# A change to a kernel

A Trainium2 kernel in Tile for eight cores. Each change is traced through the code before it is run; then its result is given, and at the end why.

## The inputs

From the reference program:

~~~python
kernel_name = 'mk_sandwich_d1_jaxref_r4_2120cc'
_drawn_inputs = setup_float32
def setup_float32(seed: int=0):
    np.random.seed(seed)
    _w = jnp.asarray
    def _L0_attn_setup():
        import jax, jax.numpy as jnp
        import numpy as np
        DIM = 512
        HIDDEN = 1024
        BATCH = 4
        SEQ = 512
        key = jax.random.key(0)
        ks = jax.random.split(key, 4)
        scale_in = 1.0 / np.sqrt(DIM)
        scale_out = 1.0 / np.sqrt(HIDDEN)
        return {'x': jax.random.normal(ks[0], (BATCH, SEQ, DIM), dtype=jnp.float32), 'W_in': jax.random.normal(ks[1], (HIDDEN, DIM), dtype=jnp.float32) * scale_in, 'b_in': jnp.zeros((HIDDEN,), dtype=jnp.float32), 'W_out': jax.random.normal(ks[2], (DIM, HIDDEN), dtype=jnp.float32) * scale_out, 'b_out': jnp.zeros((DIM,), dtype=jnp.float32), 'gamma': jnp.ones((HIDDEN,), dtype=jnp.float32), 'beta': jnp.zeros((HIDDEN,), dtype=jnp.float32)}
    _L0_attn_in = _L0_attn_setup()
    def _L0_ffn_setup():
        import jax, jax.numpy as jnp
        import numpy as np
        B, S, H, I = (1, 64, 512, 1536)
        def _quantized_matmul(x, w, scale):
            wq = w.astype(jnp.float8_e4m3fn).astype(x.dtype)
            y = jnp.einsum('bsi,io->bso', x, wq)
            return y * scale
        key = jax.random.key(0)
        ks = jax.random.split(key, 7)
        return {'x': jax.random.normal(ks[0], (B, S, H), dtype=jnp.float32), 'gate_w': jax.random.normal(ks[1], (H, I), dtype=jnp.float32) * 0.02, 'up_w': jax.random.normal(ks[2], (H, I), dtype=jnp.float32) * 0.02, 'down_w': jax.random.normal(ks[3], (I, H), dtype=jnp.float32) * 0.02, 'gate_scale': jax.random.uniform(ks[4], (I,), dtype=jnp.float32, minval=0.5, maxval=1.5), 'up_scale': jax.random.uniform(ks[5], (I,), dtype=jnp.float32, minval=0.5, maxval=1.5), 'down_scale': jax.random.uniform(ks[6], (H,), dtype=jnp.float32, minval=0.5, maxval=1.5)}
    _L0_ffn_in = _L0_ffn_setup()
    _d = {'L0_attn_x': _L0_attn_in['x'], 'L0_attn_W_in': _L0_attn_in['W_in'], 'L0_attn_b_in': _L0_attn_in['b_in'], 'L0_attn_W_out': _L0_attn_in['W_out'], 'L0_attn_b_out': _L0_attn_in['b_out'], 'L0_attn_gamma': _L0_attn_in['gamma'], 'L0_attn_beta': _L0_attn_in['beta'], 'L0_ffn_gate_w': _L0_ffn_in['gate_w'], 'L0_ffn_up_w': _L0_ffn_in['up_w'], 'L0_ffn_down_w': _L0_ffn_in['down_w'], 'L0_ffn_gate_scale': _L0_ffn_in['gate_scale'], 'L0_ffn_up_scale': _L0_ffn_in['up_scale'], 'L0_ffn_down_scale': _L0_ffn_in['down_scale']}
    _x0 = _d['L0_attn_x']
    _d['L0_attn_x'] = jax.random.normal(jax.random.fold_in(jax.random.key(0), 1), (2, 1024, 512), dtype=_x0.dtype)
    del _x0
    return _d
def setup_float32(seed=0):
    import zlib
    import numpy as np
    out = dict(_drawn_inputs(seed))
    spreads = {'L0_attn_b_in': (0.0, 0.1),
     'L0_attn_b_out': (0.0, 0.1),
     'L0_attn_gamma': (1.0, 0.2),
     'L0_attn_beta': (0.0, 0.1)}
    factors = {}
    for name, (base, spread) in spreads.items():
        noise = np.random.default_rng([zlib.crc32(name.encode()), seed]).standard_normal(out[name].shape)
        drawn = base * np.exp(spread * noise) if base else spread * noise
        out[name] = jnp.asarray(drawn.astype(out[name].dtype))
    for name, factor in factors.items():
        out[name] = (out[name] * factor).astype(out[name].dtype)
    return out
def setup_inputs():
    return {k: jnp.asarray(v).astype(jnp.bfloat16) for k, v in setup_float32(0).items()}
~~~

## The kernel

This version passes the check below.

~~~python
import itertools
import numpy as np
import concourse.bass as bass
from concourse import mybir
from concourse.kernels.custom_comms.operand import get_peer_info
from concourse.libnrt import PhysicalAddress, logical_to_physical_core_id
from concourse.masks import make_identity
BF = mybir.dt.bfloat16
F32 = mybir.dt.float32
I32 = mybir.dt.int32
U16 = mybir.dt.uint16
ACT = mybir.ActivationFunctionType
OP = mybir.AluOpType
L = 8
H = L // 2
WARM = 64
TOK = 256
MEET = 4
HALO = WARM + L
HC = HALO // L
T = HALO + TOK
C = TOK // L
CC = C + 1
TC = HC + C
NS = 4
EPS = 1e-5
NQ = 1536
WORDER = (("d", 0), ("g", 0), ("g", 1), ("d", 1), ("g", 2), ("g", 3), ("d", 2), ("u", 0), ("u", 1), ("d", 3), ("u", 2), ("u", 3))
def input_shard_spec():
    return {}
def kernel(tc, ins, outs):
    nc = tc.nc
    x, out = ins["L0_attn_x"], outs[0]
    xf = x[:, :, :].rearrange("b s d -> (b s) d")
    w_in, w_out = ins["L0_attn_W_in"], ins["L0_attn_W_out"]
    pid_sp = nc.sync.partition_id()
    mask_np = np.ones((8, 128), np.float32)
    mask_np[0] = 0.0
    mask_np[4] = 0.0
    mask_dram = nc.inline_tensor(mask_np)
    with tc.tile_pool(name="const", bufs=1) as cp, tc.tile_pool(name="work", bufs=2) as wp, \
            tc.tile_pool(name="psz", bufs=6, space=bass.MemoryType.PSUM) as ppz, \
            tc.tile_pool(name="psb", bufs=2, space=bass.MemoryType.PSUM) as ppb, \
            tc.manual_schedule():
        def psz(shape, dt, nm):
            return ppz.tile(shape, dt, name=nm, tag="z")
        def psb(shape, dt, nm):
            return ppb.tile(shape, dt, name=nm, tag="b")
        winT = [cp.tile([128, 4, 256], BF, name=f"winT{i}") for i in range(4)]
        woT = cp.tile([128, 8, 512], BF, name="woT")
        xt = [cp.tile([128, 512], BF, name=f"xt{i}") for i in range(2)]
        xh = cp.tile([HALO, 512], BF, name="xh")
        def half_rows(v, h):
            return v.rearrange("(c h e) d -> h c e d", h=2, e=H)[h]
        nc.scalar.dma_start_transpose(out=winT[0][:], in_=w_in[:256, :])
        nc.sync.dma_start(out=xt[0][:], in_=half_rows(xf[bass.ds(pid_sp * TOK, TOK), :], 0))
        nc.sync.dma_start(out=xt[1][:], in_=half_rows(xf[bass.ds(pid_sp * TOK, TOK), :], 1))
        hoff = (pid_sp * TOK + (2048 - HALO)) % 2048
        nc.sync.dma_start(out=xh[:], in_=xf[bass.ds(hoff, HALO), :])
        mask = cp.tile([128, 1], F32, name="mask")
        nc.sync.dma_start(out=mask[:], in_=mask_dram[bass.ds(pid_sp, 1), :].rearrange("o p -> p o"))
        for i in range(1, 4):
            nc.sync.dma_start_transpose(out=winT[i][:], in_=w_in[256 * i:256 * i + 256, :])
        nc.sync.dma_start_transpose(out=woT[:], in_=w_out[:, :])
        bout = cp.tile([1, 512], BF, name="bout")
        nc.sync.dma_start(out=bout[:], in_=ins["L0_attn_b_out"][:].rearrange("(o d) -> o d", o=1))
        gw = ins["L0_ffn_gate_w"][:, :].rearrange("(k p) i -> p k i", p=128)
        uw = ins["L0_ffn_up_w"][:, :].rearrange("(k p) i -> p k i", p=128)
        dw = ins["L0_ffn_down_w"][:, :].rearrange("(k p) h -> p k h", p=128)
        raw = {}
        dsc = cp.tile([128, 512], BF, name="dsc")
        for nm, k in WORDER:
            t = cp.tile([128, NQ], BF, name=f"raw{nm}{k}")
            if nm == "d":
                nc.sync.dma_start(out=t[:].rearrange("p (a h) -> p a h", a=3), in_=dw[:, 3 * k:3 * k + 3, :])
            else:
                nc.sync.dma_start(out=t[:], in_=(gw if nm == "g" else uw)[:, k, :])
            raw[nm, k] = t
        nc.sync.dma_start(out=dsc[:], in_=ins["L0_ffn_down_scale"][:].rearrange("(o d) -> o d", o=1).broadcast_to([128, 512]))
        ident = cp.tile([128, 128], BF, name="ident")
        make_identity(nc, ident[:])
        vec = cp.tile([48, 128], BF, name="vec")
        for nm, r0, n in (("L0_attn_gamma", 0, 8), ("L0_attn_b_in", 8, 8), ("L0_attn_beta", 16, 8),
                          ("L0_ffn_gate_scale", 24, 12), ("L0_ffn_up_scale", 36, 12)):
            nc.gpsimd.dma_start(out=vec[r0:r0 + n, :], in_=ins[nm][:].rearrange("(g p) -> g p", p=128))
        zero = cp.tile([128, 512], BF, name="zero")
        nc.vector.memset(zero[:], 0.0)
        stall = cp.tile([128, 9, 9], F32, name="stall")
        nc.vector.memset(stall[:], 0.0)
        nc.vector.memset(stall[:, :, 8:9], 512 * EPS)
        ystall = cp.tile([128, 3, 15], F32, name="ystall")
        nc.vector.memset(ystall[:], 0.0)
        nc.vector.memset(ystall[:, :, 14:15], 512 * EPS)
        mvall = cp.tile([128, 9, 2], F32, name="mvall")
        rsall = cp.tile([128, 9], F32, name="rsall")
        mhalf = cp.tile([128, 1], F32, name="mhalf")
        nc.vector.memset(mhalf[:], -0.5)
        ones = cp.tile([1, 128], BF, name="ones")
        nc.vector.memset(ones[:], 1.0)
        onef = cp.tile([128, 1], F32, name="onef")
        nc.vector.memset(onef[:], 1.0)
        init = cp.tile([128, 2, CC], BF, name="init")
        nc.gpsimd.memset(init[:], 0.0)
        def spin(n, cols=512):
            wu = psz([128, 512], F32, "wu")
            for _ in range(n):
                nc.tensor.matmul(wu[:, :cols], lhsT=zero[:, :128], rhs=zero[:, :cols], start=True, stop=True)
        def stats(src, parts, n):
            nc.vector.bn_stats(out=stall[:parts, n, 0:6], in_=src)
            nc.vector.bn_aggr(out=mvall[:parts, n, :], in_=stall[:parts, n, :])
            nc.gpsimd.tensor_tensor(out=rsall[:parts, n:n + 1], in0=mvall[:parts, n, 1:2], in1=mhalf[:parts, :], op=OP.pow)
        def center(out, src, parts, n):
            nc.vector.tensor_scalar(out=out, in0=src, scalar1=mvall[:parts, n, 0:1], scalar2=rsall[:parts, n:n + 1],
                                    op0=OP.subtract, op1=OP.mult)
        xT = cp.tile([128, 4, T], BF, name="xT")
        xTm = xT[:, :, HALO:].rearrange("p k (c h e) -> p k h c e", h=2, e=H)
        def x_t(n, eng, ps=psb):
            parts = srcs[n][1]
            pt = ps([128, 4, 128], BF, "ptx")
            for k in range(4):
                nc.tensor.transpose(pt[:, k, :parts], xns[n][:parts, k * 128:(k + 1) * 128], ident[:parts, :parts])
            copy = nc.vector.tensor_copy if eng is nc.vector else nc.scalar.copy
            if n < 2:
                copy(xTm[:, :, n, :, :], pt[:].rearrange("p k (c e) -> p k c e", e=H))
            else:
                copy(xT[:, :, :HALO], pt[:, :, :HALO])
        srcs = ((xt[0], 128), (xt[1], 128), (xh, HALO))
        xns = [wp.tile([128, 512], BF, name=f"xn{n}") for n in range(3)]
        def bn(n):
            src, parts = srcs[n]
            nc.vector.bn_stats(out=stall[:parts, n, 0:6], in_=src[:, :])
        def agg(n):
            parts = srcs[n][1]
            nc.vector.bn_aggr(out=mvall[:parts, n, :], in_=stall[:parts, n, :])
            nc.gpsimd.tensor_tensor(out=rsall[:parts, n:n + 1], in0=mvall[:parts, n, 1:2], in1=mhalf[:parts, :], op=OP.pow)
        def norm(n):
            src, parts = srcs[n]
            center(xns[n][:parts, :], src[:, :], parts, n)
        U = [cp.tile([128, 2, T], BF, name=f"U{i}") for i in range(NS)]
        Uv = [u[:].rearrange("p g (c e) -> p g c e", e=L) for u in U]
        pus = {}
        def u_mm(gs, n):
            for g in gs:
                if g not in pus:
                    pus[g] = psz([128, T], F32, "pu")
                pu, u = pus[g], U[g // 2]
                out = pu[:, HALO:].rearrange("p (c h e) -> p h c e", h=2, e=H)[:, n] if n < 2 else pu[:, :HALO]
                rhs = (lambda k: xTm[:, k, n, :, :]) if n < 2 else (lambda k: xT[:, k, :HALO])
                for k in range(4):
                    nc.tensor.matmul(out, lhsT=winT[g // 2][:, k, g % 2 * 128:g % 2 * 128 + 128], rhs=rhs(k), start=(k == 0), stop=(k == 3), skip_group_check=True)
        def u_main(g):
            nc.scalar.activation(U[g // 2][:, g % 2, HALO:], pus[g][:, HALO:], ACT.Identity, bias=bias[:, g:g + 1])
        def u_out(g):
            if g % 2:
                nc.vector.scalar_tensor_tensor(out=U[g // 2][:, g % 2, :], in0=pus[g][:], scalar=bias[:, g:g + 1], in1=inside[:],
                                               op0=OP.add, op1=OP.mult)
            else:
                nc.scalar.activation(U[g // 2][:, g % 2, :HALO], pus[g][:, :HALO], ACT.Identity, scale=mask[:, 0:1], bias=biasm[:, g:g + 1])
                u_main(g)
        spin(12)
        bn(0)
        agg(0)
        bn(1)
        agg(1)
        norm(0)
        bn(2)
        x_t(0, nc.vector, psz)
        agg(2)
        norm(1)
        spin(1)
        u_mm((0, 1), 0)
        x_t(1, nc.scalar, psz)
        norm(2)
        u_mm((2, 3), 0)
        pv = psb([128, 48], BF, "pv")
        nc.tensor.transpose(pv[:], vec[:], ident[:48, :48])
        vT = cp.tile([128, 48], F32, name="vT")
        nc.vector.tensor_copy(vT[:], pv[:])
        bias = cp.tile([128, 8], F32, name="bias")
        nc.vector.tensor_add(bias[:], vT[:, 8:16], vT[:, 16:24])
        biasm = cp.tile([128, 8], F32, name="biasm")
        nc.vector.tensor_scalar(out=biasm[:], in0=bias[:], scalar1=mask[:, 0:1], scalar2=None, op0=OP.mult)
        inside = cp.tile([128, T], BF, name="inside")
        nc.vector.tensor_scalar(out=inside[:], in0=zero[:, :T], scalar1=1.0, scalar2=None, op0=OP.add)
        nc.vector.tensor_scalar(out=inside[:, :HALO], in0=zero[:, :HALO], scalar1=mask[:, 0:1], scalar2=None, op0=OP.add)
        for j in range(2):
            nc.gpsimd.tensor_scalar(out=init[:, j, 0:1], in0=mask[:], scalar1=-1.0, scalar2=1.0, op0=OP.mult, op1=OP.mult)
            nc.gpsimd.tensor_copy(init[:, j, 1:2], mask[:])
        diag = [cp.tile([128, 2, 128], BF, name=f"diag{i}") for i in range(NS)]
        for g in range(8):
            nc.gpsimd.tensor_scalar(out=diag[g // 2][:, g % 2, :], in0=ident[:], scalar1=vT[:, g:g + 1],
                                    scalar2=1.0, op0=OP.mult, op1=OP.mult)
        u_mm((0, 1), 1)
        x_t(2, nc.vector, psz)
        u_mm((2, 3), 1)
        for g in range(4):
            u_mm((g,), 2)
            u_out(g)
        for g in range(4, 8):
            for n in (0, 1, 2):
                u_mm((g,), n)
            u_out(g)
        xc = [cp.tile([128, 512], F32, name=f"xc{h}") for h in range(2)]
        vx1 = cp.tile([128, 2], F32, name="vx1")
        nc.gpsimd.tensor_scalar(out=vx1[:], in0=mvall[:, 0:2, 1], scalar1=1.0, scalar2=1.0, op0=OP.add, op1=OP.mult)
        for h in range(2):
            nc.gpsimd.tensor_scalar(out=xc[h][:], in0=xt[h][:], scalar1=mvall[:, h, 0:1], scalar2=2.0 / 512, op0=OP.subtract, op1=OP.mult)
        def quant(nm, k):
            r = raw[nm, k]
            tag = "d" if nm == "d" else "w"
            m = wp.tile([128, NQ], BF, name="qm" + tag)
            tt = wp.tile([128, NQ], BF, name="qt" + tag)
            yield lambda: nc.vector.tensor_scalar(out=m[:].bitcast(U16), in0=r[:].bitcast(U16), scalar1=0x7F80, scalar2=None, op0=OP.bitwise_and)
            yield lambda: nc.vector.tensor_scalar(out=m[:], in0=m[:], scalar1=2.0 ** -6, scalar2=24.0, op0=OP.max, op1=OP.mult)
            if nm == "d" or (nm, k) == WORDER[-1]:
                nc.gpsimd.tensor_add(tt[:], r[:], m[:])
                nc.gpsimd.tensor_sub(r[:], tt[:], m[:])
            else:
                yield lambda: nc.vector.tensor_add(tt[:], r[:], m[:])
                yield lambda: nc.vector.tensor_sub(r[:], tt[:], m[:])
        wsum = cp.tile([128, 12], F32, name="wsum")
        wmean = cp.tile([128, 12], F32, name="wmean")
        def scale_down(k):
            v = raw["d", k][:].rearrange("p (a h) -> p a h", a=3)
            rows = slice(3 * k, 3 * k + 3)
            for a in range(3):
                yield lambda a=a: nc.vector.tensor_tensor_reduce(out=v[:, a, :], in0=v[:, a, :], in1=dsc[:], scale=1.0, scalar=0.0,
                                                                 op0=OP.mult, op1=OP.add, accum_out=wsum[:, 3 * k + a:3 * k + a + 1])
            yield lambda: nc.vector.tensor_scalar(out=wmean[:, rows], in0=wsum[:, rows], scalar1=1.0 / 512, scalar2=None, op0=OP.mult)
            def shifted():
                for a in range(3):
                    nc.vector.tensor_scalar(out=v[:, a, :], in0=v[:, a, :], scalar1=wmean[:, 3 * k + a:3 * k + a + 1], scalar2=None,
                                            op0=OP.subtract)
            yield shifted
        def dve_work():
            todo = [quant(nm, k) for nm, k in WORDER] + [scale_down(k) for k in range(4)]
            active = []
            while todo or active:
                if todo and len(active) < 2:
                    active.append(todo.pop(0))
                q = active.pop(0)
                op = next(q, None)
                if op:
                    yield op
                    active.append(q)
        st0 = [cp.tile([128, 2, CC], BF, name=f"st{i}") for i in range(NS)]
        S = [[cp.tile([128, 2, CC, H], BF, name=f"S{h}_{i}") for i in range(NS)] for h in range(2)]
        AHEAD = 2
        def run(steps, after=None):
            zs = {}
            def prefill(n):
                if n < len(steps):
                    i, c0, cols, e, _, _ = steps[n]
                    zs[n] = psz([128, 2, CC], F32, "z")
                    nc.tensor.matmul(zs[n][:, :, :cols], lhsT=ident[:], rhs=Uv[i][:, :, c0:c0 + cols, e], start=True, stop=False,
                                     skip_group_check=True)
            for n in range(AHEAD):
                prefill(n)
            for n, (i, c0, cols, e, src, dst) in enumerate(steps):
                z = zs.pop(n)
                for j in range(2):
                    nc.tensor.matmul(z[:, j, :cols], lhsT=diag[i][:, j, :], rhs=src(j), start=False, stop=True, skip_group_check=True)
                nc.scalar.activation(dst, z[:, :, :cols], ACT.Tanh)
                prefill(n + AHEAD)
                if after:
                    after(n)
        def main_pass(lo, first):
            steps = []
            for t in range(L):
                h, e = divmod(t, H)
                for i in range(NS):
                    if e:
                        src = (lambda j, i=i, h=h, e=e: S[h][i][:, j, lo:, e - 1])
                    elif h:
                        src = (lambda j, i=i: S[0][i][:, j, lo:, H - 1])
                    else:
                        src = (lambda j, i=i: first(i, j))
                    steps.append((i, WARM // L + lo, CC - lo, t, src, S[h][i][:, :, lo:, e]))
            return steps
        pys = [None, None]
        HALVES = (slice(0, 256), slice(256, 512))
        def y_bias(h):
            nc.tensor.matmul(pys[h][:], lhsT=ones[:], rhs=bout[:], start=True, stop=False, skip_group_check=True)
        def y_mm(h, g, a=slice(0, 512)):
            nc.tensor.matmul(pys[h][:, a], lhsT=S[h][g // 2][:, g % 2, 1:, :], rhs=woT[:, g, a], start=False, stop=(g == 7),
                             skip_group_check=True)
        steps = []
        cur = [init for _ in range(NS)]
        early = [cp.tile([128, 2, CC], BF, name=f"early{i}") for i in range(NS)]
        for k in range(WARM):
            for i in range(NS):
                nt = st0[i] if k == WARM - 1 else early[i] if k == WARM - L + MEET else wp.tile([128, 2, CC], BF, name=f"s{i}")
                steps.append((i, k // L, CC, k % L, (lambda j, t=cur[i]: t[:, j, :]), nt[:]))
                cur[i] = nt
        steps += main_pass(0, lambda i, j: st0[i][:, j, :])
        recv = [nc.dram_tensor(f"recv{n}", [8, 128, w], BF) for n, w in enumerate((512, 256, 256))]
        work = dve_work()
        def filler(n):
            k, i = divmod(n, NS)
            if i == NS - 1:
                if 2 <= k < WARM - 2:
                    op = next(work, None)
                    if op:
                        op()
            if k == WARM + MEET:
                meet(i)
            if k == WARM + MEET + 1 and i == 0:
                edge_sum()
            if k == WARM + MEET + 2 and i == NS - 1:
                edge_up()
            if k in (WARM + 1, WARM + 2) and i == 1:
                h = k - WARM - 1
                pys[h] = psb([128, 512], F32, "py")
                y_bias(h)
            if k in (WARM + 5, WARM + 6) and i == 1:
                y_mm(0, k - WARM - 5)
        apart = cp.tile([128, NS, 2, C], BF, name="apart")
        edge = cp.tile([128, 1], F32, name="edge")
        flag0 = cp.tile([1, 1], F32, name="flag0")
        def meet(i):
            nc.vector.tensor_tensor(out=apart[:, i], in0=early[i][:, :, 1:], in1=S[MEET // H][i][:, :, :C, MEET % H], op=OP.not_equal)
        def edge_sum():
            nc.vector.tensor_reduce(out=edge[:], in_=apart[:].rearrange("p i g c -> p (i g c)"), axis=mybir.AxisListType.X, op=OP.add)
        def edge_up():
            pe = psz([1, 1], F32, "pe")
            nc.tensor.matmul(pe[:], lhsT=onef[:], rhs=edge[:], start=True, stop=True)
            nc.vector.tensor_copy(flag0[:], pe[:])
        run(steps, filler)
        unmet = nc.alloc_registers("unmet")
        for r in unmet:
            nc.reg_load(r, flag0[:].bitcast(I32))
        D = cp.tile([128, NS, 2, C], BF, name="D")
        flag = cp.tile([1, 1], F32, name="flag")
        dabs = cp.tile([128, NS * 2 * C], BF, name="dabs")
        dsum = cp.tile([128, 1], F32, name="dsum")
        def differ(i, c0):
            nc.gpsimd.tensor_sub(D[:, i, :, c0:], st0[i][:, :, 1 + c0:], S[1][i][:, :, c0:C, H - 1])
        def flag_sum():
            nc.scalar.activation(dabs[:], D[:].rearrange("p i g c -> p (i g c)"), ACT.Abs, accum_out=dsum[:])
        def flag_up():
            pf = psz([1, 1], F32, "pf")
            nc.tensor.matmul(pf[:], lhsT=dsum[:], rhs=onef[:], start=True, stop=True)
            nc.scalar.copy(flag[:], pf[:])
        warm = cp.tile([128, 1], F32, name="warm")
        nc.scalar.activation(warm[:], mhalf[:], ACT.Silu)
        for a in HALVES:
            for g in range(2, 8):
                y_mm(0, g, a)
        for g in range(8):
            y_mm(1, g)
        res = [cp.tile([128, w], BF, name=f"res{n}") for n, w in enumerate((512, 256, 256))]
        x1 = [cp.tile([128, 512], F32, name=f"x1{i}") for i in range(2)]
        f = [cp.tile([128, 12, 128], BF, name=f"f{h}") for h in range(2)]
        hT = [[cp.tile([128, 2, 128], BF, name=f"hT{h}_{a}") for a in range(2)] for h in range(2)]
        hn = [[cp.tile([128, 256], BF, name=f"hn{h}_{a}") for a in range(2)] for h in range(2)]
        cov = cp.tile([128, 2], F32, name="cov")
        cov2 = cp.tile([128, 2, 2], F32, name="cov2")
        junk = cp.tile([128, 512], BF, name="junk")
        v2 = cp.tile([128, 2], F32, name="v2")
        mr = cp.tile([128, 2], F32, name="mr")
        m2 = cp.tile([128, 2], F32, name="m2")
        r2 = cp.tile([128, 2], F32, name="r2")
        def mid(h):
            n = 3 + h
            one = slice(h, h + 1)
            r, my = rsall[:, n:n + 1], mvall[:, n, 0:1]
            def covar(k):
                a = HALVES[k]
                nc.vector.tensor_tensor_reduce(out=junk[:, a], in0=pys[h][:, a], in1=xc[h][:, a], scale=1.0, scalar=0.0, op0=OP.mult,
                                               op1=OP.add, accum_out=cov2[:, h, k:k + 1])
            nc.vector.bn_stats(out=ystall[:, h, 0:6], in_=pys[h][:, HALVES[0]])
            covar(0)
            nc.vector.bn_stats(out=ystall[:, h, 6:12], in_=pys[h][:, HALVES[1]])
            nc.vector.bn_aggr(out=mvall[:, n, :], in_=ystall[:, h, :])
            nc.gpsimd.tensor_tensor(out=r, in0=mvall[:, n, 1:2], in1=mhalf[:], op=OP.pow)
            yield
            nc.gpsimd.tensor_tensor(out=mr[:, one], in0=my, in1=r, op=OP.mult)
            covar(1)
            nc.vector.tensor_tensor(out=cov[:, one], in0=cov2[:, h, 0:1], in1=cov2[:, h, 1:2], op=OP.add)
            yield
            nc.vector.scalar_tensor_tensor(out=v2[:, one], in0=r, scalar=-EPS, in1=cov[:, one], op0=OP.mult, op1=OP.add)
            nc.vector.tensor_scalar(out=m2[:, one], in0=my, scalar1=r, scalar2=mvall[:, h, 0:1], op0=OP.mult, op1=OP.add)
            nc.vector.tensor_scalar(out=v2[:, one], in0=v2[:, one], scalar1=r, scalar2=vx1[:, one], op0=OP.mult, op1=OP.add)
            nc.gpsimd.tensor_tensor(out=r2[:, one], in0=v2[:, one], in1=mhalf[:], op=OP.pow)
            for a in HALVES:
                if h:
                    yield
                nc.vector.scalar_tensor_tensor(out=x1[h][:, a], in0=pys[h][:, a], scalar=r, in1=xt[h][:, a], op0=OP.mult, op1=OP.add)
            yield
            for a in range(2):
                if h and a:
                    yield
                nc.vector.tensor_scalar(out=hn[h][a][:], in0=x1[h][:, 256 * a:256 * a + 256], scalar1=m2[:, one], scalar2=r2[:, one],
                                        op0=OP.subtract, op1=OP.mult)
            yield
            for a in range(2):
                pt = psz([128, 2, 128], BF, "pth")
                for k in range(2):
                    nc.tensor.transpose(pt[:, k, :], hn[h][a][:, k * 128:(k + 1) * 128], ident[:])
                (nc.vector.tensor_copy if a and h else nc.scalar.copy)(hT[h][a][:], pt[:])
        def shift(h):
            nc.gpsimd.tensor_scalar(out=x1[h][:], in0=x1[h][:], scalar1=mr[:, h:h + 1], scalar2=1.0, op0=OP.subtract, op1=OP.mult)
        def again(n):
            for _ in range(n):
                for i in range(NS):
                    nc.vector.tensor_copy(st0[i][:, :, 1:], S[1][i][:, :, :C, H - 1])
                run(main_pass(1, lambda i, j: st0[i][:, j, 1:]))
        def recheck():
            for i in range(NS):
                differ(i, 1)
            flag_sum()
            flag_up()
            return nc.values_load(flag[:].bitcast(I32), min_val=0, max_val=0x7FFFFFFF) > 0
        def from_the_start():
            pid = nc.partition_id()
            for i in range(NS):
                nc.vector.memset(S[1][i][:, :, 0, H - 1], 0.0)
            with tc.For_i(0, pid % 4 + 1) as b:
                rows = xf[bass.ds((pid // 4) * 1024 + b * TOK, TOK), :]
                for h in range(2):
                    nc.sync.dma_start(out=xt[h][:], in_=half_rows(rows, h))
                for h in range(2):
                    bn(h)
                    agg(h)
                    norm(h)
                    x_t(h, nc.scalar, psz)
                pus.clear()
                for g in range(8):
                    u_mm((g,), 0)
                    u_mm((g,), 1)
                    u_main(g)
                with tc.For_i(0, C) as _:
                    again(1)
                for i in range(NS):
                    nc.vector.tensor_copy(S[1][i][:, :, 0, H - 1], S[1][i][:, :, C, H - 1])
        first, other = mid(0), mid(1)
        for _ in range(3):
            next(first)
        with tc.If(nc.snap(unmet, donate=True, min_val=0, max_val=0x7FFFFFFF) > 0):
            for i in range(NS):
                differ(i, 0)
            again(1)
            with tc.If(recheck()):
                again(4)
                with tc.If(recheck()):
                    from_the_start()
            for h in range(2):
                y_bias(h)
                for g in range(8):
                    y_mm(h, g)
            redo = mid(0)
            for _ in range(3):
                next(redo)
        next(first)
        next(other)
        spin(4)
        next(first, None)
        next(other)
        def gate_up(h, j):
            pgu = psz([128, 2, 128], F32, "pgu")
            for a, nm in enumerate(("g", "u")):
                for k in range(4):
                    nc.tensor.matmul(pgu[:, a, :], lhsT=raw[nm, k][:, j * 128:(j + 1) * 128], rhs=hT[h][k // 2][:, k % 2, :],
                                     start=(k == 0), stop=(k == 3))
            sg = wp.tile([128, 128], BF, name="sg", bufs=4)
            nc.scalar.activation(sg[:], pgu[:, 0, :], ACT.Silu, scale=vT[:, 24 + j:25 + j])
            nc.vector.scalar_tensor_tensor(out=f[h][:, j, :], in0=pgu[:, 1, :], scalar=vT[:, 36 + j:37 + j], in1=sg[:],
                                           op0=OP.mult, op1=OP.mult)
        def down(h, a=slice(0, 512)):
            pd = psb([128, 512], F32, "pd")
            for k in range(12):
                lo = (k % 3) * 512
                nc.tensor.matmul(pd[:, a], lhsT=f[h][:, k, :], rhs=raw["d", k // 3][:, lo + a.start:lo + a.stop],
                                 start=(k == 0), stop=(k == 11))
            return pd
        def last(h, pds):
            for k, (pd, a) in enumerate(zip(pds, HALVES)):
                nc.vector.scalar_tensor_tensor(out=res[1 + k][:] if h else res[0][:, a], in0=pd[:, a], scalar=rsall[:, 7 + h:8 + h], in1=x1[h][:, a],
                                               op0=OP.mult, op1=OP.add)
        of = out[:, :, :].rearrange("b s d -> (b s) d").rearrange("(r c h e) d -> h c e r d", r=8, h=2, e=H)
        ob = out[:, :, :].rearrange("b s d -> (b s) d").rearrange("(c h e) d -> h c (e d)", h=2, e=H)
        of1 = out[:, :, :].rearrange("b s d -> (b s) d").rearrange("(c h e) d -> h c e d", h=2, e=H)[1]
        pieces = ((0, slice(0, 512)), (1, HALVES[0]), (1, HALVES[1]))
        def gather(cc, ns):
            engines = [mybir.EngineType.Pool, mybir.EngineType.SP] + ([mybir.EngineType.Activation] if len(ns) > 1 else [])
            for arm in tc.SwitchCoreId(engines):
                rank = arm.logical % 8
                pa = [PhysicalAddress.from_phys(logical_to_physical_core_id(arm.logical - rank + r, arm.node_id_4), node_id=arm.node_id_4)
                      for r in range(8)]
                for n in ns:
                    h, a = pieces[n]
                    if rank:
                        to = get_peer_info(arm.pa, pa[0])
                        cc.remote_dma(recv[n][rank], res[n][:], remote_sem=cc.sems[n], pid=to.peer_pid,
                                      routing_id=to.peer_routing_id, dma_engine_mask=to.peer_dma_mask)
                    else:
                        if n == ns[0]:
                            cc.wait_entry_barrier(synchronizes=[recv[n][:] for n in ns])
                            for m in ns:
                                (nc.scalar if m == 2 else nc.sync).dma_start(out=of[pieces[m][0], :, :, 0, pieces[m][1]], in_=res[m][:])
                        links = sum(bin(get_peer_info(pa[r], pa[0]).peer_dma_mask).count("1") for r in range(1, 8))
                        cc.wait_inc(cc.sems[n], links, acquire=[recv[n][:]])
                        if n == 0:
                            for lo, hi in ((1, 4), (4, 8)):
                                nc.sync.dma_start(out=ob[0, lo * C:hi * C, :], in_=recv[0][lo:hi].rearrange("r (c e) d -> (r c) (e d)", e=H))
                        else:
                            (nc.scalar if n == 2 else nc.sync).dma_start(out=of1[C:, :, a], in_=recv[n][1:].rearrange("r (c e) d -> (r c) e d", e=H))
        with tc.collective(replica_groups=[list(range(8))], shared_outs=[r[:] for r in recv], sems=3) as cc:
            for j in range(12):
                gate_up(0, j)
                if j < 5 or j == 8:
                    next(other, None)
                else:
                    for op in itertools.islice(work, 3):
                        op()
            for op in work:
                op()
            shift(0)
            shift(1)
            for j in range(2):
                gate_up(1, j)
            pd = down(0)
            for j in range(2, 12):
                gate_up(1, j)
                if j == 3:
                    stats(pd[:], 128, 7)
                if j == 5:
                    last(0, (pd, pd))
            gather(cc, (0,))
            pds = []
            for k, a in enumerate(HALVES):
                pds.append(down(1, a))
                nc.vector.bn_stats(out=ystall[:, 2, 6 * k:6 * k + 6], in_=pds[k][:, a])
            nc.vector.bn_aggr(out=mvall[:, 8, :], in_=ystall[:, 2, :])
            nc.gpsimd.tensor_tensor(out=rsall[:, 8:9], in0=mvall[:, 8, 1:2], in1=mhalf[:], op=OP.pow)
            last(1, pds)
            gather(cc, (1, 2))
~~~

## The check

Each version is built for the chip and then run in the instruction-level simulator with its race detector on. The run must end, and the outputs must be finite and agree with the reference within bounds. A version can fail by a data race, a semaphore race, a deadlock, NaN or inf, wrong values, a read of memory that it has not written, or a refusal by the build. The simulator fills memory that was never written with NaN and refuses most reads of bytes that still belong to an earlier tile. Tile gives a tile its slot at its first write; tiles of one tag take their slots in the order in which the code first writes them, while other ready work may be reordered; a deadlock over slots is found when the kernel is built.

## Change 1, to the kernel above

~~~diff
--- before.py
+++ after.py
@@ -23,6 +23,7 @@
 CC = C + 1
 TC = HC + C
 NS = 4
+EARLY = 3
 EPS = 1e-5
 NQ = 1536
 WORDER = (("d", 0), ("g", 0), ("g", 1), ("d", 1), ("g", 2), ("g", 3), ("d", 2), ("u", 0), ("u", 1), ("d", 3), ("u", 2), ("u", 3))
@@ -39,8 +40,8 @@
     mask_np[4] = 0.0
     mask_dram = nc.inline_tensor(mask_np)
     with tc.tile_pool(name="const", bufs=1) as cp, tc.tile_pool(name="work", bufs=2) as wp, \
-            tc.tile_pool(name="psz", bufs=6, space=bass.MemoryType.PSUM) as ppz, \
-            tc.tile_pool(name="psb", bufs=2, space=bass.MemoryType.PSUM) as ppb, \
+            tc.tile_pool(name="psz", bufs=5, space=bass.MemoryType.PSUM) as ppz, \
+            tc.tile_pool(name="psb", bufs=3, space=bass.MemoryType.PSUM) as ppb, \
             tc.manual_schedule():
         def psz(shape, dt, nm):
             return ppz.tile(shape, dt, name=nm, tag="z")
@@ -139,10 +140,11 @@
         U = [cp.tile([128, 2, T], BF, name=f"U{i}") for i in range(NS)]
         Uv = [u[:].rearrange("p g (c e) -> p g c e", e=L) for u in U]
         pus = {}
+        pys = {}
         def u_mm(gs, n):
             for g in gs:
                 if g not in pus:
-                    pus[g] = psz([128, T], F32, "pu")
+                    pus[g] = (psb if g == 5 and not pys else psz)([128, T], F32, "pu")
                 pu, u = pus[g], U[g // 2]
                 out = pu[:, HALO:].rearrange("p (c h e) -> p h c e", h=2, e=H)[:, n] if n < 2 else pu[:, :HALO]
                 rhs = (lambda k: xTm[:, k, n, :, :]) if n < 2 else (lambda k: xT[:, k, :HALO])
@@ -277,13 +279,26 @@
                         src = (lambda j, i=i: first(i, j))
                     steps.append((i, WARM // L + lo, CC - lo, t, src, S[h][i][:, :, lo:, e]))
             return steps
-        pys = [None, None]
         HALVES = (slice(0, 256), slice(256, 512))
-        def y_bias(h):
-            nc.tensor.matmul(pys[h][:], lhsT=ones[:], rhs=bout[:], start=True, stop=False, skip_group_check=True)
+        def y_of(h, k):
+            return pys[0, k][:, :256] if h == 0 else pys[1][:, HALVES[k]]
+        def y_new():
+            pys[0, 0] = psb([128, 512], F32, "py")
+            pys[0, 1] = psb([128, 512], F32, "py")
+            pys[1] = psb([128, 512], F32, "py")
+        def y_cols(h, a):
+            k = a.start // 256
+            return pys[1][:, a] if h else pys[0, k][:, a.start - 256 * k:a.stop - 256 * k]
+        def y_bias(h, a):
+            nc.tensor.matmul(y_cols(h, a), lhsT=ones[:], rhs=bout[:, a], start=(a.start % (512 if h else 256) == 0), stop=False,
+                             skip_group_check=True)
         def y_mm(h, g, a=slice(0, 512)):
-            nc.tensor.matmul(pys[h][:, a], lhsT=S[h][g // 2][:, g % 2, 1:, :], rhs=woT[:, g, a], start=False, stop=(g == 7),
+            nc.tensor.matmul(y_cols(h, a), lhsT=S[h][g // 2][:, g % 2, 1:, :], rhs=woT[:, g, a], start=False, stop=(g == 7),
                              skip_group_check=True)
+        QUARTERS = [slice(128 * k, 128 * k + 128) for k in range(4)]
+        PARTS = (HALVES, (slice(0, 512),))
+        pieces_of_y = [(y_bias, h, a) for h in range(2) for a in QUARTERS]
+        early_y = [(y_mm, 0, g, a) for g in range(EARLY) for a in QUARTERS]
         steps = []
         cur = [init for _ in range(NS)]
         early = [cp.tile([128, 2, CC], BF, name=f"early{i}") for i in range(NS)]
@@ -308,12 +323,14 @@
                 edge_sum()
             if k == WARM + MEET + 2 and i == NS - 1:
                 edge_up()
-            if k in (WARM + 1, WARM + 2) and i == 1:
-                h = k - WARM - 1
-                pys[h] = psb([128, 512], F32, "py")
-                y_bias(h)
-            if k in (WARM + 5, WARM + 6) and i == 1:
-                y_mm(0, k - WARM - 5)
+            if n == NS * (WARM - 4):
+                y_new()
+            if k >= WARM - 4 and pieces_of_y:
+                fn, *args = pieces_of_y.pop(0)
+                fn(*args)
+            if n > NS * (WARM + H) and early_y:
+                fn, *args = early_y.pop(0)
+                fn(*args)
         apart = cp.tile([128, NS, 2, C], BF, name="apart")
         edge = cp.tile([128, 1], F32, name="edge")
         flag0 = cp.tile([1, 1], F32, name="flag0")
@@ -344,7 +361,7 @@
         warm = cp.tile([128, 1], F32, name="warm")
         nc.scalar.activation(warm[:], mhalf[:], ACT.Silu)
         for a in HALVES:
-            for g in range(2, 8):
+            for g in range(EARLY, 8):
                 y_mm(0, g, a)
         for g in range(8):
             y_mm(1, g)
@@ -366,11 +383,11 @@
             r, my = rsall[:, n:n + 1], mvall[:, n, 0:1]
             def covar(k):
                 a = HALVES[k]
-                nc.vector.tensor_tensor_reduce(out=junk[:, a], in0=pys[h][:, a], in1=xc[h][:, a], scale=1.0, scalar=0.0, op0=OP.mult,
+                nc.vector.tensor_tensor_reduce(out=junk[:, a], in0=y_of(h, k), in1=xc[h][:, a], scale=1.0, scalar=0.0, op0=OP.mult,
                                                op1=OP.add, accum_out=cov2[:, h, k:k + 1])
-            nc.vector.bn_stats(out=ystall[:, h, 0:6], in_=pys[h][:, HALVES[0]])
+            nc.vector.bn_stats(out=ystall[:, h, 0:6], in_=y_of(h, 0))
             covar(0)
-            nc.vector.bn_stats(out=ystall[:, h, 6:12], in_=pys[h][:, HALVES[1]])
+            nc.vector.bn_stats(out=ystall[:, h, 6:12], in_=y_of(h, 1))
             nc.vector.bn_aggr(out=mvall[:, n, :], in_=ystall[:, h, :])
             nc.gpsimd.tensor_tensor(out=r, in0=mvall[:, n, 1:2], in1=mhalf[:], op=OP.pow)
             yield
@@ -382,10 +399,10 @@
             nc.vector.tensor_scalar(out=m2[:, one], in0=my, scalar1=r, scalar2=mvall[:, h, 0:1], op0=OP.mult, op1=OP.add)
             nc.vector.tensor_scalar(out=v2[:, one], in0=v2[:, one], scalar1=r, scalar2=vx1[:, one], op0=OP.mult, op1=OP.add)
             nc.gpsimd.tensor_tensor(out=r2[:, one], in0=v2[:, one], in1=mhalf[:], op=OP.pow)
-            for a in HALVES:
+            for k, a in enumerate(HALVES):
                 if h:
                     yield
-                nc.vector.scalar_tensor_tensor(out=x1[h][:, a], in0=pys[h][:, a], scalar=r, in1=xt[h][:, a], op0=OP.mult, op1=OP.add)
+                nc.vector.scalar_tensor_tensor(out=x1[h][:, a], in0=y_of(h, k), scalar=r, in1=xt[h][:, a], op0=OP.mult, op1=OP.add)
             yield
             for a in range(2):
                 if h and a:
@@ -445,9 +462,10 @@
                 with tc.If(recheck()):
                     from_the_start()
             for h in range(2):
-                y_bias(h)
-                for g in range(8):
-                    y_mm(h, g)
+                for a in PARTS[h]:
+                    y_bias(h, a)
+                    for g in range(8):
+                        y_mm(h, g, a)
             redo = mid(0)
             for _ in range(3):
                 next(redo)
~~~

### Trace

1. Hunks in the diff's order.
 - `EARLY = 3`: a new constant beside the existing list `early`.
 - Pools: `psz` 6 to 5 slots, `psb` 2 to 3 slots.
 - `pys = {}` moves ahead of `u_mm`; `pu` of g = 5 goes to tag "b" while `pys` is empty.
 - New helpers `y_of`, `y_new`, `y_cols`; `y_bias(h, a)` and `y_mm` use `y_cols`; lists `QUARTERS`, `PARTS`, `pieces_of_y`, `early_y`.
 - `filler`: `y_new` at n = 240, one bias piece per step, early `y_mm` pieces after n = 272.
 - The tail loop starts at `EARLY`.
 - `mid` reads through `y_of`.
 - The `If` body rebuilds y by `PARTS`.

2. PSUM space. A [128, 512] F32 tile is 2048 bytes, one bank. 5 + 3 = 8 banks, and the Trainium skill gives 8 banks per partition. `pu` is 328 × 4 = 1312 bytes, so it fits a "b" slot too. No SBUF tile is added. Space closes.

3. Do five "z" slots carry the opening? First writes in code order: wu, ptx0, wu, pu0, pu1, ptx1, pu2, pu3, pu4, pu6, pu7.
 - The first five fill slots 0 to 4.
 - ptx1 needs the first wu, whose matmuls are earlier on TensorE.
 - pu2 finds a slot free: ptx0's only reader is the vector copy in `x_t(0, nc.vector, psz)`, earlier in code.
 - pu3 finds one too: only TensorE touches the second wu, before it.
 - Live now: pu0 to pu3, with ptx1 released by `x_t(1, nc.scalar, psz)`'s copy. pu4 finds room, and `u_out(0)` to `u_out(3)` all precede its first write.
 - pu6 and pu7 come after those releases.
 Every freeing access stands earlier in code than the write that waits for it, so no cycle forms.

4. Tag "b" in the opening: pv, ptx of `x_t(2, nc.vector, psz)`. That call passes `psz`, but the pass above left ptx2 out of "z", so the two must be reconciled. The printed line is `x_t(2, nc.vector, psz)`: ptx2 is a "z" tile, first written after pu3. Step 3 is corrected: ptx2 takes ptx1's slot with pu0 to pu3 live, which is exactly five. ptx2 is released by its vector copy into `xT[:, :, :HALO]`. pu4's first write follows `u_out(0)` and the rest, so it takes any freed slot. Could the vector copy of ptx2 wait for something that waits for pu4? It needs only its transposes, which need `xns[2]` from `norm(2)`, earlier. `u_mm((2, 3), 1)` touches already allocated tiles. The opening still closes.

5. Tag "b" afterwards: pv, pu5, py(0,0), py(0,1), py(1), pd, pd, pd. With three slots: pv takes one, pu5 the second, py(0,0) the third, py(0,1) pv's and py(1) pu5's, both released long before n = 240 by `nc.vector.tensor_copy(vT[:], pv[:])` and `u_out(5)`. The three pd tiles need the three y tiles freed. py(0,k) is last read by `mid(0)`'s x1 lines, or by `redo` inside the `If`, before the collective. py(1) is read by `other`. `mid(1)` has seven yields: two before and two inside the x1 loop's reach, then one, then one at a = 1, then one, plus the first stage, so eight `next` calls finish it. Two come before the collective and six at j = 0 to 4 and 8. All precede `down(0)`. No slot deadlock.

6. Does `from_the_start` ask for a fourth "b" tile? It calls `pus.clear()` and then `u_mm((g,), 0)` with g = 5 while three y tiles are still to be rewritten. The condition is `g == 5 and not pys`. `y_new` ran at build during `run(steps, filler)`, so `pys` is non-empty and g = 5 goes to "z". Each g there is written and read by `u_main(g)` in turn, and no "z" tile is live across the block, so five slots suffice. This is the place where the guard matters, and it holds.

7. The scan. `prefill` keeps two z tiles ahead; at most three are live, with `pe` as a fourth. Later `pth` and `pgu` are each read soon after being written: `pgu` by the Silu and the vector `scalar_tensor_tensor` of the same `gate_up`; `wu` only TensorE touches. Five is enough.

8. Bias pieces and the written bits. n = 240 runs `y_new()` and then, in the same call, pops piece 0. n = 240 to 247 issue:
 - (0, 0:128): py(0,0) columns 0:128, start since 0 % 256 = 0.
 - (0, 128:256): columns 128:256, no start.
 - (0, 256:384): k = 1, py(0,1) columns 0:128, start.
 - (0, 384:512): py(0,1) columns 128:256, no start.
 - (1, 0:128): start since 0 % 512 = 0; then 128, 256 and 384 without start.
 Does a piece without start add to stale data? The Trainium skill's PSUM page says a `first_mm` matmul clears the bits of the whole 2 KiB bank over the quadrants written, and a later matmul without it overwrites where the bit is clear. The output covers all 128 partitions, and each tile owns its bank, so columns 128 onward are overwritten. The starting piece comes first on TensorE, whose matmuls run in program order by the same page. No later start falls in those banks before y is read, since the `If` body is the only other starter. Sound.

9. Early products. `n > NS * (WARM + H)` is n > 272, so n = 273 to 284 pop the 12 pieces; the last step is n = 287, so none is left over. They read `S[0][g // 2][:, g % 2, 1:, :]` for g = 0, 1, 2, that is S[0][0] and S[0][1]. Their last slice, e = 3, is written at t = 3, n = 268 and 269, and the activation for that n is issued before `after(n)`. Are the bytes written in code before the read? Yes, by four steps or more. Bias pieces ended at n = 247, so accumulation follows the bias.

10. Completeness of y. h = 0: g = 0, 1, 2 over four quarters, then `range(EARLY, 8)` = 3 to 7 over both halves: each column gets eight products once. `y_cols(0, slice(256, 512))` gives py(0,1) columns 0:256. h = 1: `y_mm(1, g)` uses the full slice of py(1). No call uses h = 0 with a 512-wide slice, which would have crossed into unused columns: the `If` uses `PARTS[0] = HALVES` and `PARTS[1]` full.

11. The `If` body. For h = 0 each half starts with `y_bias`, start true for 0 and 256, on two different banks, followed by eight products. For h = 1 the start at 0 covers 512 columns. Wipe of another group? Separate banks, so none. `mid(0)`'s reads before and `redo` after are the same tiles, and Tile tracks those dependencies.

12. `mid` reads. `y_of(0, k)` is `pys[0, k][:, :256]`, all written; `y_of(1, k)` is the half of py(1). Shapes are [128, 256], as `xc[h][:, a]`, `junk[:, a]` and `xt[h][:, a]` need. Each vector instruction still has one PSUM input, which the PSUM page requires. VectorE may now read py(0,0) while TensorE writes py(0,1): different banks, so no collision. All old indexings of `pys` are replaced.

13. Names. `fn, *args` is local to `filler`; the lists are mutated, not rebound. `EARLY` and `early` differ, and `pieces_of_y` does not shadow `pieces`. No loose end.

14. Weighing. No fault was found. The riskiest new accesses are the bias pieces without start, closed by `start=(a.start % (512 if h else 256) == 0)` on the first piece of each bank, and the borrowed "b" slot for g = 5, closed by `not pys`. What remains is a small doubt about slot handling at build. The forecast is a pass.

Verdict before the run: it passes the check (chance of passing: 92 in 100).

### Result

The version passed the check.

## Why change 1 passed

A near version deadlocked:

~~~text
concourse.bass_interp.DeadlockException: Deadlock detected!
Tile pu_3280 (needed by I-2485, BassTileConditionalBlock from kernel.py::460) is waiting for a slot of tag 'b' of pool 'psb' (bufs=3); all of that tag's slots are held by py_1966, py_1967, py_1968.
If the tiles on a line above must be live at the same time, raise bufs= for their tag or give some of them another tag.
Core 0, ins I-3490, InstMatmult from kernel.py::293 deadlocked waiting for instruction I-2485, BassTileConditionalBlock from kernel.py::460 to start in instruction I-3490
[cut]
~~~

From that version to this one:

~~~diff
--- before.py
+++ after.py
@@ -141,8 +141,9 @@
         Uv = [u[:].rearrange("p g (c e) -> p g c e", e=L) for u in U]
         pus = {}
+        pys = {}
         def u_mm(gs, n):
             for g in gs:
                 if g not in pus:
-                    pus[g] = (psb if g == 5 else psz)([128, T], F32, "pu")
+                    pus[g] = (psb if g == 5 and not pys else psz)([128, T], F32, "pu")
                 pu, u = pus[g], U[g // 2]
                 out = pu[:, HALO:].rearrange("p (c h e) -> p h c e", h=2, e=H)[:, n] if n < 2 else pu[:, :HALO]
@@ -279,5 +280,4 @@
                     steps.append((i, WARM // L + lo, CC - lo, t, src, S[h][i][:, :, lo:, e]))
             return steps
-        pys = {}
         HALVES = (slice(0, 256), slice(256, 512))
         def y_of(h, k):
~~~

The place that could most easily break is `from_the_start()`. It runs `pus.clear()` and calls `u_mm` again inside the nested `tc.If`, so `pu` of g = 5 needs a slot a second time. By then the three `py` tiles that `y_new()` made hold all three slots of tag "b". The `If` body rewrites them after `from_the_start()`, `redo` reads py(0,0) and py(0,1) there, and `other` reads py(1) after it; `first` made its last read of y before the block, in its third `next`. None can be released before the block starts.

`(psb if g == 5 and not pys else psz)` keeps it right: `pys` is empty in the opening, so g = 5 borrows a "b" slot there. It is filled when the recovery code is traced, so g = 5 goes to "z", where each `pu` is done after `u_main(g)`.

The near version lacked `and not pys`. Its message names exactly this: `pu_3280`, needed by the conditional block I-2485, waits for tag 'b' with bufs=3, held by `py_1966, py_1967, py_1968`. By the diff's line numbers, line 460 is the outer `with tc.If(recheck()):`, around the one that calls `from_the_start()`, and line 293 is the matmul of `y_bias`. So the waiting I-3490, an `InstMatmult`, stands after that block, in the body of the outermost `If`.

The deciding rule comes from the message: the block cannot start until a slot is free for the tile that it needs, and the holders live past its start. Whether the recovery branch ran in the passing simulation is not shown.

On a chip. No chip run of this version is shown, and a pass in the simulator leaves that open.

The trace in hindsight. The forecast was right. Step 6 decided it: it asked whether `from_the_start` wants a fourth "b" tile and closed it with `not pys`, the very words that the near version lacks. Step 3's list leaves out ptx2 between pu3 and pu4, and step 4's opening words "Tag "b" in the opening: pv, ptx of" are false, since that call passes `psz`; step 4 itself sets both right. The other counts hold on recount: bias pieces at n = 240 to 247, early products at n = 273 to 284 of 288 steps, eight `next(other)` calls for seven yields. The pass settles the doubt in step 14 about slot handling at build.

To carry over. When a tile borrows a slot of another tag, trace every later call of the helper that makes it, code inside conditional blocks included, and check at each call which tiles hold that tag and whether they are used in or after the block.
